# A change to a kernel

A Trainium2 kernel in raw Bass. Each change is traced through the code before it is run; then its result is given, and at the end why.

## The inputs

The reference program's inputs, by name, type and shape:

~~~text
x: float32 [8, 512, 256]
ctx_768: float32 [8, 64, 192]
L0_xattn_ln1_w: float32 [256]
L0_xattn_ln1_b: float32 [256]
L0_xattn_ln2_w: float32 [192]
L0_xattn_ln2_b: float32 [192]
L0_xattn_ln3_w: float32 [256]
L0_xattn_ln3_b: float32 [256]
L0_xattn_Wq: float32 [256, 256]
L0_xattn_Wkv: float32 [192, 512]
L0_xattn_Wproj: float32 [256, 256]
L0_xattn_bproj: float32 [256]
L0_xattn_W1: float32 [256, 1024]
L0_xattn_b1: float32 [1024]
L0_xattn_W2: float32 [1024, 256]
L0_xattn_b2: float32 [256]
L1_xattn_Wq1: float32 [256, 1024]
L1_xattn_Wk1: float32 [256, 1024]
L1_xattn_Wv1: float32 [256, 1024]
L1_xattn_Wo1: float32 [1024, 256]
L1_xattn_bo1: float32 [256]
L1_xattn_Wq2: float32 [256, 1024]
L1_xattn_Wk2: float32 [192, 1024]
L1_xattn_Wv2: float32 [192, 1024]
L1_xattn_Wo2: float32 [1024, 256]
L1_xattn_bo2: float32 [256]
L1_xattn_Wp: float32 [256, 2048]
L1_xattn_bp: float32 [2048]
L1_xattn_Wf: float32 [1024, 256]
L1_xattn_bf: float32 [256]
L1_xattn_g1: float32 [256]
L1_xattn_b1: float32 [256]
L1_xattn_g2: float32 [256]
L1_xattn_b2: float32 [256]
L1_xattn_g3: float32 [256]
L1_xattn_b3: float32 [256]
~~~

## The kernel

This version passes the check below. Parts that the changes do not touch are left out, as marked.

~~~python
import numpy as np
import concourse.bass as bass
# ... lines 3 to 8 stand in the diff
AX = mybir.AxisListType
NB, NT, C, CC, NK, FF = 8, 512, 256, 192, 64, 1024
EPS = 1e-5
P_LN1W, P_LN1B, P_LN2W, P_LN2B, P_LN3W, P_LN3B = 0, 2, 4, 6, 8, 10
P_G1, P_B1, P_G2, P_B2, P_G3, P_B3 = 12, 14, 16, 18, 20, 22
# ... lines 14 to 29 left out
class Line:
    def __init__(self, eng, sem):
        self.eng, self.sem, self.count, self.items, self.seen = eng, sem, 0, [], {}
    def wait(self, *marks):
        for m in marks:
            if m is None:
                continue
            sem, n = m
            if self.seen.get(sem.name, 0) >= n:
                continue
            self.seen[sem.name] = n
            self.items.append((0, self.eng.wait_ge, (sem, n), {}))
    def quiet(self, f, *a, **k):
        self.items.append((0, f, a, k))
    def do(self, f, *a, **k):
        self.items.append((1, f, a, k))
        self.count += 1
        return (self.sem, self.count)
    def last(self):
        return (self.sem, self.count)
# ... lines 50 to 54 left out
class Port:
    def __init__(self, sem):
        self.sem, self.count = sem, 0
    def start(self, line, out, in_):
        line.items.append((16, line.eng.dma_start, (out, in_), {}))
        line.items[-1] = (0, start_dma, (line.eng, out, in_, self.sem), {})
        self.count += 16
        return (self.sem, self.count)
def start_dma(eng, out, in_, sem):
    eng.dma_start(out, in_).then_inc(sem, 16)
def build(nc, x, ctx_in, par, con, bias, wts, out):
    es = ExitStack()
    with es:
        R = es.enter_context(nc.sbuf_tensor("R", [128, NR], FR))
        F = es.enter_context(nc.sbuf_tensor("F", [128, NF], FP))
        PS = es.enter_context(nc.psum_tensor("PS", [128, 4096], FP))
        xs = nc.dram_tensor("xs", [NB, NT, C], FP, kind="Internal").ap()
        sd = nc.dram_tensor("sd", [4, 4096], FP, kind="Internal").ap()
        def sem(n):
            return es.enter_context(nc.semaphore(n))
        pe = Line(nc.tensor, sem("pe_done"))
        act = Line(nc.scalar, sem("act_done"))
        dve = Line(nc.vector, sem("dve_done"))
        pool = Line(nc.gpsimd, sem("pool_done"))
        sp = Line(nc.sync, sem("sp_done"))
        lines = [pe, act, dve, pool, sp]
        pt_x = [Port(sem(f"x_in{i}")) for i in range(4)]
        pt_o = [Port(sem(f"x_out{i}")) for i in range(4)]
        pt_w = [Port(sem(f"w_in{i}")) for i in range(16)]
        pt_c = Port(sem("const_in"))
# ... lines 85 to 89 left out
        def shaped(a, off, dims):
            n = int(np.prod(dims))
            v = a[:, off:off + n]
            names = "abcd"[:len(dims)]
            if len(dims) > 1:
                v = v.rearrange("p (" + " ".join(names) + ") -> p " + " ".join(names),
                                **dict(zip(names, dims)))
            return v
        class Area:
            def __init__(self, a, size, base=0):
                self.a, self.size, self.at, self.base = a, size, base, base
            def take(self, *dims):
                off = self.at
                self.at += int(np.prod(dims))
                assert self.at <= self.size, (self.at, self.size)
                return shaped(self.a, off, dims)
        ra, fa = Area(R, NR), Area(F, NF)
        def pair(*dims):
            return ra.take(*dims), ra.take(*dims)
        def f32(ap):
            return ap.bitcast(FP)
        def bank(i, n=1):
            return PS[:, 512 * i:512 * (i + n)]
        free = [[] for _ in range(8)]
        def barrier():
            marks = [ln.last() for ln in (pe, act, dve, pool)] + [(p.sem, p.count) for p in ports if p.count]
            for ln in lines:
                ln.wait(*marks)
# ... lines 118 to 120 left out
        def one(o, l, r, start, stop, mark=False, share=False):
            f = pe.do if mark else pe.quiet
# ... lines 123 to 127 left out
        def rnd(line, o, i):
            if line is act:
                return act.do(nc.scalar.activation, o, i, ACT.Identity)
            if line is dve:
                return dve.do(nc.vector.tensor_copy, o, i)
            return pool.do(nc.gpsimd.tensor_scalar, o, i, 1.0, 1.0, ALU.mult, ALU.mult)
        def rest(line, o, i, hi):
            return line.do(line.eng.tensor_tensor, o, i, f32(hi), ALU.subtract)
        ident = fa.take(128)
        prm = fa.take(NPAR)
        ve = fa.take(4)
        rstd = fa.take(4)
        mhalf = fa.take(4)
        stt = fa.take(4, 6)
        mv = fa.take(4, 2)
        X = [fa.take(4, C) for _ in range(2)]
        brow = fa.take(C)
# ... lines 145 to 150 stand in the diff
        def view(t, b):
            return t[b].rearrange("(p q) c -> p q c", p=128)
# ... lines 153 to 168 stand in the diff
            for q in range(4):
                m = dve.do(nc.vector.bn_aggr, mv[:, q, :], stt[:, q, :])
            dve.wait(m)
            m = dve.do(nc.vector.tensor_scalar, ve, mv[:, :, 1], EPS, None, ALU.add)
# ... lines 173 to 175 left out
            for q in range(4):
                m = dve.do(nc.vector.tensor_scalar, xt[:, q, 0:n], src[:, q, 0:n], mv[:, q, 0:1],
                           rstd[:, q:q + 1], ALU.subtract, ALU.mult)
            return m
# ... lines 180 to 187 stand in the diff
                for q in range(4):
                    f = pe.do if q == 3 else pe.quiet
                    m = f(nc.tensor.transpose, bank(b0 + k)[:, 128 * q:128 * q + 128],
                          xt[:, q, 128 * k:128 * k + 128], ident)
            act.wait(m)
            for k in range(2):
                ln["b"] = act.do(nc.scalar.activation, xf[:, k, :], bank(b0 + k), ACT.Identity,
                                 scale=prm[:, wcol + k:wcol + k + 1], bias=prm[:, bcol + k:bcol + k + 1])
                free[b0 + k] = [ln["b"]]
        def ln_c(b):
            nh, nl = ns[b % 2]
# ... lines 199 to 235 stand in the diff
            if last:
                store_x(b, dst, x_ready[b])
                x_free[b % len(X)] = x_ready[b]
            return m
        def o_half(W, wk, slots, ready, b, half, bk):
            pe.wait(*free[bk], *ready)
            for q in (2 * half, 2 * half + 1):
                o = bank(bk)[:, 256 * (q % 2):256 * (q % 2) + 256]
                for i, (oh, ol) in enumerate(slots):
                    m = mm3(o, (oh[:, 128 * q:128 * q + 128], ol[:, 128 * q:128 * q + 128]),
                            (W[0][:, wk + i, :], W[1][:, wk + i, :]), i == 0, i == 1, mark=(i == 1))
            xv = X[b % len(X)][:, 2 * half:2 * half + 2, :]
            dve.wait(m, x_ready[b])
            x_ready[b] = dve.do(nc.vector.tensor_tensor, xv,
                                bank(bk).rearrange("p (a c) -> p a c", a=2), xv, ALU.add)
# ... lines 251 to 260 stand in the diff
            KT = pair(2, NT)
            VF = pair(C)
            stage = fa.take(4 * 512)
            self_ = X[2][:, 0:2, :].rearrange("p a b -> p (a b)").rearrange("p (a b) -> p a b", a=4)
            pst = [stage[:, 1024 * i:1024 * i + 1024] for i in range(2)]
            SQ = [fa.take(32) for _ in range(2)]
            SR = [fa.take(32) for _ in range(2)]
            M = fa.take(4, 128)
            OFs, SF, RS = [fa.take(NT) for _ in range(2)], fa.take(NT), fa.take(NT)
            q_s = [pair(NT) for _ in range(3)]
            k_s = [pair(512) for _ in range(3)]
# ... lines 272 to 277 stand in the diff
            pt_c.start(sp, m2f, con[:, K_M2:K_M2 + 256].rearrange("p (a b) -> p a b", a=4))
            m = pt_c.start(sp, self_, con[:, K_S1:K_S1 + 512].rearrange("p (a b) -> p a b", a=4))
# ... lines 280 to 286 stand in the diff
                dve.do(nc.vector.memset, f32(v[1])[:, :, 64:128], 0.0)
            c_ready = rnd(dve, sel, self_)
            z = dve.do(nc.vector.memset, M, 0.0)
            a = stats(cx, CC, cin)
            for k, n in ((0, 128), (1, 64)):
                pe.wait(a)
                for q in range(4):
                    f = pe.do if q == 3 else pe.quiet
                    m = f(nc.tensor.transpose, bank(k)[0:n, 128 * q:128 * q + 128],
                          xt[:, q, 128 * k:128 * k + n], ident)
            act.wait(m)
            for k, n in ((0, 128), (1, 64)):
                m = act.do(nc.scalar.activation, xf[0:n, k, :], bank(k)[0:n, :], ACT.Identity,
                           scale=prm[0:n, P_LN2W + k:P_LN2W + k + 1], bias=prm[0:n, P_LN2B + k:P_LN2B + k + 1])
                dve.wait(m)
                h = rnd(dve, yn[0][0:n, k, :], xf[0:n, k, :])
                dve.wait(h)
                l = rest(dve, yn[1][0:n, k, :], xf[0:n, k, :], yn[0][0:n, k, :])
                dve.wait(l)
                for part in range(2):
# ... lines 307 to 313 stand in the diff
                pe.wait(y, *w["kv"])
                for k, n in ((0, 128), (1, 64)):
                    m = mm3(bank(2 + g), [v[0:n, k, 128 * g:128 * g + 128] for v in Wk],
                            [v[0:n, k, :] for v in yn], k == 0, k == 1, mark=(k == 1))
                act.wait(m)
                h = rnd(act, KT[0][:, g, :], bank(2 + g))
                dve.wait(h)
                kt_ready = rest(dve, KT[1][:, g, :], bank(2 + g), KT[0][:, g, :])
            ln_a(0)
            ln_b(6, P_LN1W, P_LN1B, ln["a"])
            n_ready = {0: ln_c(0)}
            for i in range(6):
                free[i] = [act.last()]
            NU = 2 * NB
            q_rdy, k_rdy, v_rdy, nm_rdy, o_rdy = {}, {}, {}, {}, {}
            s1_done, c_done, d_done = {}, {}, {}
            ex = {"n": 0, "st": [None, None]}
            p_rdy, p_free, pw = {}, {}, {}
            nmr = {"red": None}
            norm = {"of": None, "rs": None, "sq": None}
            vf = {"free": None}
            def A(w_, bk):
                b, g = divmod(w_, 2)
                s = w_ % 3
                pe.wait(n_ready[b], *w["q"], *free[bk])
# ... lines 339 to 343 left out
                act.wait(m, c_done.get(w_ - 3))
# ... lines 345 to 348 left out
            def K(w_):
                b, g = divmod(w_, 2)
                pool.wait(kt_ready, c_ready, c_done.get(w_ - 3))
# ... lines 352 to 356 left out
            def V(b, bk):
                pe.wait(*w["kv"], *free[bk])
# ... lines 359 to 366 left out
            def VM(u):
                pool.wait(vf["rdy"], d_done.get(u - 3))
# ... lines 369 to 383 left out
            def NM(u, bk):
# ... lines 385 to 389 left out
                act.wait(m, c_done.get(u - 1))
# ... lines 391 to 408 left out
            def Ph(t, j, e):
                pool.wait(e, d_done.get((t - 1, j)))
# ... lines 411 to 414 left out
            def D(d, j):
# ... lines 416 to 423 left out
                act.wait(m, norm.get(("m1", d - 1)))
                e1 = act.do(nc.scalar.activation, SF[half, :], bank(bk)[64:128, :], ACT.Identity)
                act.wait(o_rdy.get(d - 2))
                e2 = act.do(nc.scalar.activation, OFs[k][half, :], bank(bk)[0:64, :], ACT.Identity)
                free[bk] = [e2]
                norm["e2", d] = e2
                if j == 1:
                    sp.wait(e1, norm.get(("r", d - 2)))
                    norm["m1", d] = pt_1[k].start(sp, SQ[k], SF[0:128:16, :])
            def N1(d):
                k = d % 2
                dve.wait(norm["m1", d], norm.get(("m2", d - 2)))
                m = dve.do(nc.vector.reciprocal, SR[k], SQ[k])
                norm["r", d] = m
                sp.wait(m)
                norm["m2", d] = m2_ = pt_2[k].start(sp, sd[k].rearrange("(p k) -> p k", k=32), SR[k])
                sp.wait(m2_, norm.get(("mul", d - 1)))
                norm["m3", d] = pt_3[k].start(sp, RS, sd[k].rearrange("(h n) -> h n", h=8).unsqueeze(1)
                                              .to_broadcast([8, 16, NT]))
            def N2(d):
                s, k = d % 4, d % 2
                dve.wait(norm["m3", d], norm["e2", d])
                m = dve.do(nc.vector.tensor_tensor, OFs[k], OFs[k], RS, ALU.mult)
                norm["mul", d] = m
                pool.wait(m, e_done.get(d - 4))
                h = rnd(pool, o_s[s][0], OFs[k])
                pool.wait(h)
# ... lines 451 to 456 stand in the diff
                norm_next = ok(w_) and w_ % 2 == 1 and nb_ < NB
                if ok(t):
                    ex = Cc(t, 0)
# ... lines 460 to 478 left out
                if norm_next:
                    ln_a(nb_)
# ... lines 481 to 491 left out
                if norm_next:
                    ln_b(6, P_LN1W, P_LN1B, ln["a"])
                    n_ready[nb_] = ln_c(nb_)
                if ok(u):
                    VM(u)
                if ok(e) and e % 2 == 1:
                    e_done[e] = e_done[e - 1] = o_proj(Wp, 0, [o_s[(e - 1) % 4], o_s[e % 4]], [o_rdy[e], *w["proj"]],
# ... lines 499 to 517 stand in the diff
            nb = {"n": 0}
            def up(n):
                b, m_ = divmod(n, 8)
                pe.wait(n_ready[b], *w[names[0]])
                bks = []
                for g in range(per):
                    bk = nb["n"] % 4
                    nb["n"] += 1
                    bks.append(bk)
                    c0 = FF * g + 128 * m_
                    pe.wait(*free[bk])
# ... lines 529 to 534 stand in the diff
                if gated:
                    act.wait(m, gfree.get(n - 3))
                    g = act.do(nc.scalar.activation, gf[s], bank(bks[1]), ACT.Gelu,
                               bias=prm[:, P_FBP + 8 + m_:P_FBP + 9 + m_])
                    dve.wait(g, hfree.get(n - 3))
                    h = dve.do(nc.vector.scalar_tensor_tensor, out=hf[s], in0=bank(bks[0]),
                               scalar=prm[:, P_FBP + m_:P_FBP + m_ + 1], in1=gf[s], op0=ALU.add, op1=ALU.mult)
                    gfree[n] = h
                    free[bks[0]], free[bks[1]] = [h], [g]
                else:
                    act.wait(m, hfree.get(n - 3))
                    h = act.do(nc.scalar.activation, hf[s], bank(bks[0]), ACT.Gelu,
                               bias=prm[:, P_FB1 + m_:P_FB1 + m_ + 1])
                    free[bks[0]] = [h]
                pool.wait(h, o_done.get(n - 4))
                hh = rnd(pool, hs[n % 4][0], hf[s])
                dve.wait(hh)
                h_rdy[n] = hfree[n] = rest(dve, hs[n % 4][1], hf[s], hs[n % 4][0])
            def down(n):
# ... lines 554 to 557 left out
                    pe.wait(*free[o0], *free[o0 + 1])
                for q in range(4):
                    o = bank(o0 + q // 2)[:, 256 * (q % 2):256 * (q % 2) + 256]
# ... lines 561 to 567 stand in the diff
                        xv = X[b % len(X)][:, 2 * i:2 * i + 2, :]
                        r = dve.do(nc.vector.tensor_tensor, xv,
                                   bank(o0 + i).rearrange("p (a c) -> p a c", a=2), xv, ALU.add)
                        free[o0 + i] = [r]
                    x_free[b % len(X)] = r
                    store_x(b, dst, r)
            for n in range(N + 2):
                if n < N:
                    up(n)
                    b, m_ = divmod(n, 8)
                    if b + 1 < NB:
                        if m_ == 2:
                            load_x(b + 1, src)
                        if m_ == 4:
                            ln_a(b + 1)
                        if m_ == 6:
                            k = nb["n"] % 4
                            b0 = k if k < 3 else 0
                            ln_b(b0, wcol, bcol, ln["a"])
# ... lines 587 to 595 stand in the diff
            o_s = [pair(NT) for _ in range(2)]
            wk = fa.take(6 * 512)
            pst = [wk[:, 1024 * i:1024 * i + 1024] for i in range(2)]
            OA, OB = wk[:, 2048:2560], wk[:, 2560:3072]
            RS = fa.take(NT)
# ... lines 601 to 609 stand in the diff
                    dve.do(nc.vector.memset, f32(qb[i][h])[low, :], 0.0)
                    k0 = dve.do(nc.vector.memset, f32(kb[i][h])[low, :], 0.0)
            dve.wait(k0)
            for i in range(2):
                for h in range(2):
# ... lines 615 to 623 stand in the diff
            ex = {"n": 0, "st": [None, None]}
            nmr = {"red": None}
            identity = ACT.Identity
            def QK(u, b0, parts):
                b, p = divmod(u, 8)
                i = u % 2
                pe.wait(n_ready[b], *w["q1"], *w["k1"])
                for n in parts:
                    W = (Wq, Wk)[n]
                    pe.wait(*free[b0 + n])
# ... lines 634 to 639 stand in the diff
                            src = bank(b0)[64 * h:64 * h + 64, :]
                            hi = act.do(nc.scalar.activation, qa[i][h][top, :], src, identity)
                            q2 = act.do(nc.scalar.activation, qa[i][h][low, :], src, identity)
                            dve.wait(q2)
                            r = dve.do(nc.vector.tensor_tensor, qb[i][h][top, :], src,
                                       f32(qa[i][h])[top, :], ALU.subtract)
                        q_rdy[u] = [q2, r]
                        free[b0] = [q2, r]
                    else:
                        act.wait(m)
                        for h in range(2):
                            src = bank(b0 + 1)[64 * h:64 * h + 64, :]
                            hi = act.do(nc.scalar.activation, ka[i][h][top, :], src, identity)
                            pool.wait(hi, k0)
                            k2 = rnd(pool, kb[i][h][top, :], f32(ka[i][h])[top, :])
                            dve.wait(hi)
                            r = dve.do(nc.vector.tensor_tensor, ka[i][h][low, :], src,
                                       f32(ka[i][h])[top, :], ALU.subtract)
                        ka_rdy[u], k_rdy[u] = r, [k2, r]
                        free[b0 + 1] = [hi, r]
            def V(u, bk):
# ... lines 661 to 663 left out
                c0 = 128 * p
                pe.wait(n_ready[b], *w["v1"], *free[bk])
                for i in range(2):
                    kt = 2 * half + i
                    o = bank(bk)[:, 256 * i:256 * i + 256]
# ... lines 669 to 674 stand in the diff
                src = bank(bk).rearrange("p (t a e) -> p t a e", t=2, a=2)
                for e in range(2):
                    h = act.do(nc.scalar.activation, v_s[s][0][:, 2 * half:2 * half + 2, :, 128 * e:128 * e + 64],
                               src[:, :, :, 64 * e:64 * e + 64], identity)
                dve.wait(h)
                for e in range(2):
                    r = rest(dve, v_s[s][1][:, 2 * half:2 * half + 2, :, 128 * e:128 * e + 64],
                             src[:, :, :, 64 * e:64 * e + 64],
# ... lines 683 to 685 left out
            def B(u, q, b0):
                i = u % 2
                pe.wait(*q_rdy[u], ka_rdy[u], *free[b0], *free[b0 + 1])
                for h in range(2):
                    m = one(bank(b0 + h), qa[i][h][:, 128 * q:128 * q + 128], ka[i][h], True, True, mark=(h == 1))
                dve.wait(m, nmr["red"], z)
                r = dve.do(nc.vector.tensor_reduce, M[:, q, 0:128:64], bank(b0, 2).rearrange("p (a b) -> p a b", a=2),
                           AX.X, ALU.max)
                free[b0], free[b0 + 1] = [r], [r]
                nmr[q] = r
            def NM(u, bk):
# ... lines 697 to 701 left out
                act.wait(m, c_done.get(u - 2), k0)
# ... lines 703 to 712 left out
            def C2(t, j):
# ... lines 714 to 721 left out
                act.wait(m, ex["st"][n])
# ... lines 723 to 725 left out
            def Pj(t, j, n, e):
                pool.wait(e, p_free.get((t - 1, j)))
                return rnd(pool, P[0][:, j, :], pst[n])
            def Pl(t, j, n, h):
                dve.wait(h)
                l = rest(dve, P[1][:, j, :], pst[n], P[0][:, j, :])
                p_rdy[t, j] = l
                ex["st"][n] = l
            def D(d, j):
# ... lines 735 to 740 left out
                for h in range(2):
                    cs = slice(64 * h, 64 * h + 128)
                    ph, pl = [v[:, j, NT * h:NT * h + NT] for v in P]
                    m = mm3(bank(4 + h), (vh[:, j, i, cs], vl[:, j, i, cs]), (ph, pl), j == 0, j == 3,
                            mark=(h == 1))
                p_free[d, j] = m
                if j == 3:
                    k = d % 2
                    act.wait(m, norm.get(("m1", d - 1)))
                    act.do(nc.scalar.activation, OB[64:65, :], bank(4)[64:65, :], identity)
                    e1 = act.do(nc.scalar.activation, OB[0:1, :], bank(5)[0:1, :], identity)
                    act.wait(o_rdy.get(d - 1))
                    act.do(nc.scalar.activation, OA[0:64, :], bank(4)[0:64, :], identity)
                    e2 = act.do(nc.scalar.activation, OA[64:128, :], bank(5)[64:128, :], identity)
                    free[4] = free[5] = [e2]
                    sp.wait(e1, norm.get(("r", d - 2)))
                    pt_1[k].start(sp, SQ[k][0:64, :], OB[64:65, :])
                    norm["m1", d] = pt_1[k].start(sp, SQ[k][64:128, :], OB[0:1, :])
                    norm["e2"] = e2
            def N1(d):
                k = d % 2
                dve.wait(norm["m1", d], norm.get(("m2", d - 2)))
                m = dve.do(nc.vector.reciprocal, SR[k], SQ[k])
                norm["r", d] = m
                sp.wait(m)
                dr = sd[k]
                m2 = pt_2[k].start(sp, dr[0:1024].rearrange("(p k) -> p k", k=8), SR[k])
                norm["m2", d] = m2
                sp.wait(m2, norm.get(("mul", d - 1)))
                for h in range(2):
                    m3 = pt_3[k].start(sp, RS[64 * h:64 * h + 64, :],
                                       dr[512 * h:512 * h + 512].partition_broadcast(64))
                norm["m3", d] = m3
            def N2(d):
                s = d % 2
                pool.wait(norm["m3", d], norm["e2"])
                m = pool.do(nc.gpsimd.tensor_tensor, OA, OA, RS, ALU.mult)
                norm["mul", d] = m
                pool.wait(m, e_done.get(d - 2))
# ... lines 780 to 790 left out
            for s in range(-1, NU + 4):
                t, u, d = s, s + 1, s - 1
                b, p = divmod(max(t, 0), 8)
                for j in range(4):
# ... lines 795 to 800 left out
                    if late:
                        Pl(*late.pop())
# ... lines 803 to 812 left out
                    if ok(t):
                        late.append((t, j, n, Pj(t, j, n, ex_m)))
                    e = s - 2 if j == 3 else s - 3
                    if j % 2 == 1 and 0 <= e < NU and e % 2 == 1:
# ... lines 817 to 819 left out
                    if ok(u) and j in (1, 2):
                        B(u, 2 * j - 2, 2)
                    if ok(d - 1) and j == 0:
# ... lines 823 to 828 stand in the diff
                if t >= 0 and b + 1 < NB:
                    if p == 3:
# ... lines 831 to 839 stand in the diff
            X.append(fa.take(4, C))
            cT = ns[1]
            stage = fa.take(8 * 512)
            pst = [stage[:, 1024 * i:1024 * i + 1024] for i in range(1)]
            OFs = [stage[:, 1024 * i:1024 * i + 1024].rearrange("p (a b) -> p a b", a=2) for i in (1, 2)]
            RS = stage[:, 3072:4096].rearrange("p (a b) -> p a b", a=2)
            SF = fa.take(NT)
            M = fa.take(4, 128)
            one_head = f32(m4)[:, 0, 0:64:32]
            SQ, SR = [fa.take(16) for _ in range(2)], [fa.take(16) for _ in range(2)]
            q_s = [pair(2, NT) for _ in range(2)]
            k_s = [pair(2, 128) for _ in range(3)]
            v_s = [pair(2, 128) for _ in range(4)]
# ... lines 853 to 892 stand in the diff
            p_rdy, p_free = {}, {}
            pf = {"p": None}
            nmr = {"red": None}
            fl = lambda v: v.rearrange("p a b -> p (a b)")
            def A(w_, i, bk):
# ... lines 898 to 900 left out
                pe.wait(n_ready[b], *w["q2"], *free[bk])
                for k in range(2):
                    m = mm3(bank(bk), [v[:, k, 128 * p:128 * p + 128] for v in Wq],
                            [v[:, k, :] for v in ns[b % 2]], k == 0, k == 1, mark=(k == 1))
                act.wait(m, c_done.get(w_ - 2))
# ... lines 906 to 911 stand in the diff
            def KV(w_):
                b, v4 = divmod(w_, 4)
                s = w_ % 4
                pe.wait(y, *w["v2"], *w["k2"], *free[7])
                for k, n in ((0, 128), (1, 64)):
                    mm3(bank(7)[:, 0:256], [v[0:n, k, b, :, :].rearrange("p a b -> p (a b)") for v in cd],
                        [v[0:n, k, 256 * v4:256 * v4 + 256] for v in Wv], k == 0, k == 1)
                for i in range(2):
                    c0 = 128 * (2 * v4 + i)
# ... lines 921 to 926 stand in the diff
                for (hi, lo), src, used in parts:
                    act.wait(m, c_ready, used)
                    for a in range(2):
                        cols = slice(64 * a, 64 * a + 64)
                        sv = src if src.shape[2] == 64 else src[:, :, cols]
                        g = one_head[:, a:a + 1]
                        h = act.do(nc.scalar.activation, hi[:, :, cols], sv, ACT.Identity, scale=g)
                        jobs.append((lo[:, :, cols], sv, g, f32(hi)[:, :, cols]))
                dve.wait(h)
                for lo, sv, g, hi in jobs:
                    m = dve.do(nc.vector.scalar_tensor_tensor, out=lo, in0=sv, scalar=g, in1=hi,
# ... lines 938 to 940 left out
            def B(u, i):
# ... lines 942 to 947 left out
                r = dve.do(nc.vector.tensor_reduce, M[:, :, 64 * i:64 * i + 64:32],
                           bank(bk).rearrange("p (q h k) -> p q h k", q=4, h=2), AX.X, ALU.max)
                free[bk] = [r]
                nmr["r"] = r
            def NM(u, bk):
# ... lines 953 to 957 left out
                act.wait(m, c_done.get(u - 1))
# ... lines 959 to 972 left out
            def Ph(t, e):
                pool.wait(e, d_done.get(t - 1))
# ... lines 975 to 978 left out
            def D(d):
# ... lines 980 to 984 left out
                act.wait(ms, norm.get(("m1", d - 1)))
                e1 = act.do(nc.scalar.activation, SF, bank(4), ACT.Identity)
                free[4] = [e1]
                sp.wait(e1, norm.get(("r", d - 2)))
                norm["m1", d] = pt_1[k].start(sp, SQ[k], SF[0:128:32, :])
                for i in range(2):
                    pe.wait(*free[2 + i])
                    m = mm3(bank(2 + i), [v[:, i, :] for v in v_s[s]], [v[:, i, :] for v in P], True, True, mark=True)
                    act.wait(m, o_rdy.get(d - 2))
# ... lines 994 to 997 left out
            def N1(d):
                k = d % 2
                dve.wait(norm["m1", d], norm.get(("m2", d - 2)))
                m = dve.do(nc.vector.reciprocal, SR[k], SQ[k])
                norm["r", d] = m
                sp.wait(m)
# ... lines 1004 to 1006 left out
                sp.wait(m2, norm.get(("mul", d - 1)))
# ... lines 1008 to 1011 left out
            def N2(d):
                k = d % 2
                dve.wait(norm["m3", d], norm["e2", d])
                m = dve.do(nc.vector.tensor_tensor, fl(OFs[k]), fl(OFs[k]), fl(RS), ALU.mult)
                norm["mul", d] = m
                pool.wait(m, e_done.get(d - 2))
# ... lines 1018 to 1028 left out
            for s in range(-2, NU + 4):
# ... lines 1030 to 1046 left out
                if ok(w_) and w_ % 4 == 3 and nb_ < NB:
                    ln_b(6, P_G2, P_B2, ln["a"])
                    n_ready[nb_] = ln_c(nb_)
# ... lines 1050 to 1058 left out
                    NM(u, 5)
                if ok(e):
                    E(e, 1)
                if ok(w_) and w_ % 4 == 2 and nb_ < NB:
# ... lines 1063 to 1084 stand in the diff
            sp.play()
        @block.tensor
        def _(e):
            pe.play()
        @block.scalar
        def _(e):
            act.play()
        @block.vector
        def _(e):
            dve.play()
# ... lines 1095 to 1101 stand in the diff
      "o2": "L1_xattn_Wo2", "p": "L1_xattn_Wp", "f": "L1_xattn_Wf"}
_COLS = ["L0_xattn_ln1_w", "L0_xattn_ln1_b", "L0_xattn_ln2_w", "L0_xattn_ln2_b", "L0_xattn_ln3_w",
         "L0_xattn_ln3_b", "L1_xattn_g1", "L1_xattn_b1", "L1_xattn_g2", "L1_xattn_b2", "L1_xattn_g3",
         "L1_xattn_b3", "L0_xattn_b1", "L1_xattn_bp"]
# ... lines 1106 to 1111 left out
def kernel(**inputs):
    import concourse.bacc as _bacc
    from concourse.bass_utils import run_bass_kernel_spmd as _run
    nc = _bacc.Bacc("TRN2", target_bir_lowering=False, num_devices=1)
    a = {k: np.asarray(v) for k, v in inputs.items()}
    arrays = {"x": np.ascontiguousarray(a["x"]), "ctx": np.ascontiguousarray(a["ctx_768"]),
              "par": np.ascontiguousarray(np.concatenate([_columns(a[k]) for k in _COLS], axis=1)),
              "con": constants(),
              "bias": np.ascontiguousarray(np.stack([a[k] for k in _ROWS]))}
    for k, name in _W.items():
# ... lines 1122 to 1128 left out
~~~

## The check

Each version is built for the chip and then run in the instruction-level simulator with its race detector on. The run must end, and the outputs must be finite and agree with the reference within bounds. A version can fail by a data race, a semaphore race, a deadlock, NaN or inf, wrong values, a read of memory that it has not written, or a refusal by the build. The simulator fills memory that was never written with NaN and refuses most reads of bytes that still belong to an earlier tile. The race detector takes semaphore waits and drains, with what follows from them, as order. Queue order serves between TensorE's matmuls and transposes, except in the row-tile case below; on another engine it does not order a compute instruction's write after an earlier compute instruction's read, whatever the distance. It also counts as data races, when nothing orders them, two engines on one PSUM bank and 32-partition quadrant, reads included; two matmuls from different row tiles of one tiling mode into one bank and quadrant; and two Pool instructions in which different Q7 cores both read or both write the same 16 partitions, the cores being counted from each operand's start partition. A wait on an engine's compute instruction covers its earlier compute instructions. Most reads of SBUF or PSUM bytes last written under another tensor's name are refused, padding included.

## Change 1, to the kernel above

~~~diff
--- before.py
+++ after.py
@@ -3,6 +3,7 @@
 from concourse import mybir
 from concourse.alu_op_type import AluOpType as ALU
 from contextlib import ExitStack
+from functools import partial
 FP = mybir.dt.float32
 FR = mybir.dt.float32r
 ACT = mybir.ActivationFunctionType
@@ -145,6 +146,8 @@
         xt = fa.take(4, C)
         xf = xt.rearrange("p a b -> p (a b)").rearrange("p (a b) -> p a b", a=2)
         ns = [pair(2, NT) for _ in range(2)]
+        slot = [ra.take(4096) for _ in range(3)]
+        slot_read = [None] * 4
         c_in = pt_c.start(sp, ident, con[:, K_ID:K_ID + 128])
         c_in = pt_c.start(sp, prm, par)
         k_mh = pool.do(nc.gpsimd.memset, mhalf, -0.5)
@@ -153,16 +156,17 @@
         x_ready = {}
         x_free = [None] * 4
         sto = [None] * 4
+        stored = {}
         def load_x(b, src):
-            sp.wait(x_free[b % len(X)], sto[b % len(X)])
+            sp.wait(x_free[b % len(X)], sto[b % len(X)], stored.get(b))
             x_ready[b] = pt_x[b % len(X)].start(sp, X[b % len(X)], view(src, b))
         def store_x(b, dst, done):
             sp.wait(done)
-            sto[b % len(X)] = pt_o[b % len(X)].start(sp, view(dst, b), X[b % len(X)])
-        ln = {"xt_free": None}
+            stored[b] = sto[b % len(X)] = pt_o[b % len(X)].start(sp, view(dst, b), X[b % len(X)])
+        ln = {"xt_free": [], "bias": None}
         n_free = [None, None]
         def stats(src, n, ready):
-            dve.wait(ready, ln["xt_free"], c_in)
+            dve.wait(ready, *ln["xt_free"], c_in)
             for q in range(4):
                 m = dve.do(nc.vector.bn_stats, stt[:, q, :], src[:, q, 0:n])
             dve.wait(m)
@@ -180,8 +184,8 @@
         def ln_a(b):
             ln["a"] = stats(X[b % len(X)], C, x_ready[b])
             pool.wait(ln["a"], b_in[0])
-            x_ready[b] = pool.do(nc.gpsimd.tensor_tensor, X[b % len(X)], X[b % len(X)],
-                                 brow.unsqueeze(1).to_broadcast([128, 4, C]), ALU.add)
+            ln["bias"] = x_ready[b] = pool.do(nc.gpsimd.tensor_tensor, X[b % len(X)], X[b % len(X)],
+                                              brow.unsqueeze(1).to_broadcast([128, 4, C]), ALU.add)
         def ln_b(b0, wcol, bcol, ready):
             for k in range(2):
                 pe.wait(ready, *free[b0 + k])
@@ -199,37 +203,69 @@
             pool.wait(ln["b"], n_free[b % 2])
             m = rnd(pool, nh, xf)
             pool.wait(m)
-            ln["xt_free"] = rest(pool, nl, xf, nh)
-            return ln["xt_free"]
+            m = rest(pool, nl, xf, nh)
+            ln["xt_free"] = [m]
+            return m
         b_in = [None]
         def take_bias(i):
+            sp.wait(ln["bias"])
             b_in[0] = pt_b.start(sp, brow, bias[i].partition_broadcast(128))
-        def weights(names, stage):
+        w = {}
+        def place(key):
+            at = {"w1": 1, "w2": 2, "q1": 0, "k1": 3, "v1": 1, "o1": 2, "q2": 3, "k2": 0, "v2": 1, "o2": 2, "f": 1}
+            if key == "p":
+                return shaped(slot[0], 0, (2, 2 * FF)), shaped(slot[3], 0, (2, 2 * FF)), (0, 3)
+            if key in at:
+                i, off, n = at[key], 0, 2048
+                dims = (8, C) if key in ("w2", "o1", "o2", "f") else (2, 1024)
+            else:
+                i = 0
+                off, n, dims = {"kv": (0, 1024, (2, 512)), "q": (2048, 512, (2, C)), "proj": (3072, 512, (2, C))}[key]
+            return shaped(slot[i], off, dims), shaped(slot[i], off + n, dims), (i,)
+        def split(key):
+            return place(key)[0:2]
+        def fetch(keys, stage, used):
             n_st = stage.shape[1] // 512
-            used = [None] * n_st
-            jobs = []
-            for key, hi, lo in names:
+            steps = []
+            def step(i, key, hi, lo, src, n, cols, slots):
+                s = i % n_st
+                st = stage[0:n, 512 * s:512 * s + cols]
+                sp.wait(*used[s])
+                m = pt_w[s].start(sp, st, src)
+                dve.wait(m, *[slot_read[j] for j in slots])
+                h = rnd(dve, hi, st)
+                eng = pool if i % 3 == 0 else dve
+                eng.wait(h)
+                m = rest(eng, lo, st, hi)
+                used[s] = [m]
+                marks[key][eng is pool] = m
+                w[key] = list(marks[key].values())
+            marks = {key: {} for key in keys}
+            for key in keys:
+                hi, lo, slots = place(key)
                 src = wts[key]
                 rows, cols = src.shape
                 for k in range((rows + 127) // 128):
                     n = min(128, rows - 128 * k)
                     for c0 in range(0, cols, 512):
-                        w = min(512, cols - c0)
-                        jobs.append((key, hi[0:n, k, c0:c0 + w], lo[0:n, k, c0:c0 + w],
-                                     src[128 * k:128 * k + n, c0:c0 + w], n, w))
-            done = {}
-            for i, (key, hi, lo, src, n, w) in enumerate(jobs):
-                s = i % n_st
-                st = stage[0:n, 512 * s:512 * s + w]
-                sp.wait(used[s])
-                m = pt_w[s].start(sp, st, src)
-                dve.wait(m)
-                h = rnd(dve, hi, st)
-                eng = pool if i % 3 == 0 else dve
-                eng.wait(h)
-                used[s] = rest(eng, lo, st, hi)
-                done.setdefault(key, {})[eng is pool] = used[s]
-            return {k: list(v.values()) for k, v in done.items()}
+                        c1 = min(cols, c0 + 512)
+                        steps.append(partial(step, len(steps), key, hi[0:n, k, c0:c1], lo[0:n, k, c0:c1],
+                                             src[128 * k:128 * k + n, c0:c1], n, c1 - c0, slots))
+            return steps
+        def run(steps):
+            while steps:
+                steps.pop(0)()
+        first_n = {}
+        def opening(bi, wcol, bcol, b0):
+            def rows():
+                take_bias(bi)
+                load_x(0, xs)
+            def norm_a():
+                ln_a(0)
+            def norm_b():
+                ln_b(b0, wcol, bcol, ln["a"])
+                first_n[0] = ln_c(0)
+            return [rows, norm_a, norm_b]
         def o_proj(W, wk, slots, ready, b, last, dst, b0=6):
             for half in range(2):
                 m = o_half(W, wk, slots, ready, b, half, b0 + half)
@@ -251,10 +287,9 @@
             free[bk] = [x_ready[b]]
             return m
         def phase1():
-            Wq, Wk, Wp = pair(2, 256), pair(2, 512), pair(2, 256)
+            Wq, Wk, Wp = split("q"), split("kv"), split("proj")
             sel = ra.take(4, 128)
             yd = pair(2, NB, 2, NK)
-            yn = pair(2, NT)
             X.extend(fa.take(4, C) for _ in range(2))
             m1f = fa.take(8, 64)
             m2f = fa.take(4, 64)
@@ -272,6 +307,7 @@
             v_s = [pair(4, 128) for _ in range(3)]
             nm_s = ra.take(NT)
             P = pair(4, NT)
+            yn = P[0][:, 0:2, :], P[0][:, 2:4, :]
             o_s = [pair(NT) for _ in range(4)]
             take_bias(0)
             pt_c.start(sp, m1f, con[:, K_M1:K_M1 + 512].rearrange("p (a b) -> p a b", a=8))
@@ -280,7 +316,7 @@
             cx = X[1][:, :, 0:CC]
             cin = pt_x[1].start(sp, cx, ctx_in.rearrange("b s c -> (b s) c").rearrange("(q p) c -> p q c", p=128))
             load_x(0, x)
-            w = weights([("kv", *Wk), ("q", *Wq), ("proj", *Wp)], stage)
+            run(fetch(("kv", "q", "proj"), stage, [[] for _ in range(4)]))
             dve.wait(m)
             for v in v_s:
                 rnd(dve, v[0][:, :, 64:128], m2f)
@@ -307,7 +343,7 @@
                     for d in range(2):
                         y = dve.do(nc.vector.tensor_copy, yd[part][0:n, k, :, d, :],
                                    f32(yn[part])[0:n, k, :].rearrange("p (b s) -> p b s", b=NB))
-            ln["xt_free"] = l
+            ln["xt_free"] = [l]
             x_free[1] = a
             x_free[2] = c_ready
             for g in range(2):
@@ -451,6 +487,7 @@
                 o_rdy[d] = rest(pool, o_s[s][1], OFs[k], o_s[s][0])
             ok = lambda v: 0 <= v < NU
             st_free, e_done = [None, None], {}
+            ahead = fetch(("w1", "w2"), fa.take(512), [[]])
             for s in range(-2, NU + 4):
                 t, u, w_, d, e = s, s + 1, s + 2, s - 1, s - 3
                 nb_ = w_ // 2 + 1
@@ -499,19 +536,18 @@
                                                        e // 2, True, xs, 2)
                 if ok(w_) and w_ % 2 == 0 and nb_ < NB:
                     load_x(nb_, x)
-        def mlp(gated, bi, wcol, bcol, names, src, dst):
-            W1 = pair(2, 2 * FF if gated else FF)
-            W2 = pair(8, C)
-            stage = fa.take(6 * 512)
+                if s > 0 and ahead:
+                    ahead.pop(0)()
+                if s == NU - 3:
+                    ahead += opening(1, P_LN3W, P_LN3B, 6)
+            run(ahead)
+        def mlp(gated, wcol, bcol, names, src, dst):
+            W1, W2 = split(names[0]), split(names[1])
             hf = [fa.take(NT) for _ in range(3)]
             gf = [fa.take(NT) for _ in range(3)] if gated else None
             hs = [pair(NT) for _ in range(4)]
-            take_bias(bi)
-            load_x(0, src)
-            w = weights([(names[0], *W1), (names[1], *W2)], stage)
-            ln_a(0)
-            ln_b(0, wcol, bcol, ln["a"])
-            n_ready = {0: ln_c(0)}
+            n_ready = dict(first_n)
+            ahead = [] if gated else fetch(("q1", "k1"), fa.take(1024), [[], []])
             N = 8 * NB
             h_rdy, o_done, hfree, gfree = {}, {}, {}, {}
             per = 2 if gated else 1
@@ -529,6 +565,7 @@
                     for k in range(2):
                         m = mm3(bank(bk), [v[:, k, c0:c0 + 128] for v in W1], [v[:, k, :] for v in ns[b % 2]],
                                 k == 0, k == 1, mark=(k == 1))
+                slot_read[1] = m
                 if m_ == 7:
                     n_free[b % 2] = m
                 s = n % 3
@@ -561,7 +598,7 @@
                     lhs = [v[:, 128 * q:128 * q + 128] for v in hs[n % 4]]
                     m = mm3(o, lhs, [v[:, m_, :] for v in W2], m_ == 0 and q % 2 == 0, m_ == 7,
                             mark=(q == 3), share=True)
-                o_done[n] = m
+                o_done[n] = slot_read[2] = m
                 if m_ == 7:
                     dve.wait(m, x_ready[b])
                     for i in range(2):
@@ -587,9 +624,16 @@
                             n_ready[b + 1] = ln_c(b + 1)
                 if n >= 2:
                     down(n - 2)
+                if 40 < n and ahead:
+                    ahead.pop(0)()
+                if n == 56 and not gated:
+                    run(ahead)
+                    ahead = opening(2, P_G1, P_B1, 4)
+                if n == N and not gated:
+                    run(ahead)
+                    run(fetch(("v1",), fa.take(1024), [[], []]))
         def phase3():
-            Wq, Wk, Wv = pair(2, 1024), pair(2, 1024), pair(2, 1024)
-            Wo = pair(8, C)
+            Wq, Wk, Wv, Wo = split("q1"), split("k1"), split("v1"), split("o1")
             ka, kb, qa, qb = [[[ra.take(NT) for _ in range(2)] for _ in range(2)] for _ in range(4)]
             v_s = [pair(4, 2, 192) for _ in range(2)]
             P = pair(4, 2 * NT)
@@ -601,9 +645,6 @@
             M = fa.take(4, 128)
             SQ, SR = [fa.take(8) for _ in range(2)], [fa.take(8) for _ in range(2)]
             top, low = slice(0, 64), slice(64, 128)
-            take_bias(2)
-            load_x(0, xs)
-            w = weights([("q1", *Wq), ("k1", *Wk), ("v1", *Wv), ("o1", *Wo)], wk)
             z = dve.do(nc.vector.memset, M, 0.0)
             for i in range(2):
                 for h in range(2):
@@ -615,9 +656,9 @@
                     k0 = dve.do(nc.vector.memset, f32(kb[i][h])[64:65, :], 1.0)
                 pool.do(nc.gpsimd.memset, f32(v_s[i][0][:, :, :, 64:128]), 1.0)
                 v0 = pool.do(nc.gpsimd.memset, f32(v_s[i][1][:, :, :, 64:128]), 0.0)
-            ln_a(0)
-            ln_b(6, P_G1, P_B1, ln["a"])
-            n_ready = {0: ln_c(0)}
+            n_ready = dict(first_n)
+            ahead = fetch(("o1",), wk[:, 2048:3072], [[], []])
+            run(ahead)
             NU = 8 * NB
             q_rdy, k_rdy, v_rdy, nm_rdy, o_rdy, norm = {}, {}, {}, {}, {}, {}
             c_done, p_rdy, p_free, e_done, ka_rdy = {}, {}, {}, {}, {}
@@ -634,6 +675,7 @@
                     for k in range(2):
                         m = mm3(bank(b0 + n), [v[:, k, 128 * p:128 * p + 128] for v in W],
                                 [v[:, k, :] for v in ns[b % 2]], k == 0, k == 1, mark=(k == 1))
+                    slot_read[3 * n] = m
                     if n == 0:
                         act.wait(m, c_done.get(u - 2))
                         for h in range(2):
@@ -669,6 +711,7 @@
                     for k in range(2):
                         m = mm3(o, [v[:, k, 128 * kt:128 * kt + 128] for v in ns[b % 2]],
                                 [v[:, k, c0:c0 + 256] for v in Wv], k == 0, k == 1, mark=(k == 1))
+                slot_read[1] = m
                 if p == 6 and half == 1:
                     n_free[b % 2] = m
                 act.wait(m, p_free.get((2 * g - 3, 3)), v0)
@@ -823,6 +866,12 @@
                         N1(d - 1)
                     if ok(d - 1) and j == 2:
                         N2(d - 1)
+                    if s == NU - 1 and j == 0:
+                        ahead = opening(3, P_G2, P_B2, 6)
+                        ahead[1:1] = [*fetch(("k2", "q2", "v2"), xt.rearrange("p a b -> p (a b)"),
+                                             [list(ln["xt_free"]) for _ in range(2)]), context]
+                    elif s >= NU - 1 and ahead:
+                        ahead.pop(0)()
                     if j == 2 and p == 6 and t >= 0 and b + 1 < NB:
                         ln_b(6, P_G1, P_B1, ln["a"])
                         n_ready[b + 1] = ln_c(b + 1)
@@ -831,9 +880,25 @@
                         load_x(b + 1, xs)
                     if p == 4:
                         ln_a(b + 1)
+            run(ahead)
+        def context():
+            cx = xt[:, :, 0:CC]
+            sp.wait(*[m for key in ("k2", "q2", "v2") for m in w[key]])
+            cin = pt_c.start(sp, cx, ctx_in.rearrange("b s c -> (b s) c").rearrange("(q p) c -> p q c", p=128))
+            for k, n in ((0, 128), (1, 64)):
+                pe.wait(cin, *free[6 + k])
+                for q in range(4):
+                    f = pe.do if q == 3 else pe.quiet
+                    m = f(nc.tensor.transpose, bank(6 + k)[0:n, 128 * q:128 * q + 128],
+                          cx[:, q, 128 * k:128 * k + n], ident)
+                act.wait(m, n_free[1])
+                h = rnd(act, ns[1][0][0:n, k, :], bank(6 + k)[0:n, :])
+                dve.wait(h)
+                l = rest(dve, ns[1][1][0:n, k, :], bank(6 + k)[0:n, :], ns[1][0][0:n, k, :])
+                free[6 + k] = [l]
+            ln["xt_free"] = [m]
         def phase4():
-            Wq, Wo = pair(2, 1024), pair(8, C)
-            Wk, Wv = pair(2, 1024), pair(2, 1024)
+            Wq, Wk, Wv, Wo = split("q2"), split("k2"), split("v2"), split("o2")
             cd = pair(2, NB, 2, NK)
             m4 = ra.take(2, 128)
             sel = ra.take(2, 128)
@@ -853,40 +918,22 @@
             nm_s = ra.take(NT)
             P = pair(2, NT)
             o_s = [[pair(NT) for _ in range(2)] for _ in range(2)]
-            take_bias(3)
             pt_c.start(sp, M[:, 0:2, :], con[:, K_M4:K_M4 + 256].rearrange("p (a b) -> p a b", a=2))
             m = pt_c.start(sp, M[:, 2:4, :], con[:, K_S4:K_S4 + 256].rearrange("p (a b) -> p a b", a=2))
-            cx = X[1][:, :, 0:CC]
-            cin = pt_x[1].start(sp, cx, ctx_in.rearrange("b s c -> (b s) c").rearrange("(q p) c -> p q c", p=128))
-            load_x(0, xs)
-            w = weights([("k2", *Wk), ("q2", *Wq), ("v2", *Wv), ("o2", *Wo)], stage)
+            run(fetch(("o2",), stage, [[] for _ in range(8)]))
             dve.wait(m)
             rnd(dve, m4, M[:, 0:2, :])
             c_ready = rnd(dve, sel, M[:, 2:4, :])
             dve.wait(c_ready)
             z = dve.do(nc.vector.memset, M, 0.0)
             for k, n in ((0, 128), (1, 64)):
-                pe.wait(cin)
-                for q in range(4):
-                    f = pe.do if q == 3 else pe.quiet
-                    m = f(nc.tensor.transpose, bank(k)[0:n, 128 * q:128 * q + 128],
-                          cx[:, q, 128 * k:128 * k + n], ident)
-                x_free[1] = m
-                act.wait(m)
-                h = rnd(act, cT[0][0:n, k, :], bank(k)[0:n, :])
-                dve.wait(h)
-                l = rest(dve, cT[1][0:n, k, :], bank(k)[0:n, :], cT[0][0:n, k, :])
-                dve.wait(l)
                 for part in range(2):
                     for dd in range(2):
                         y = dve.do(nc.vector.tensor_copy, cd[part][0:n, k, :, dd, :],
                                    f32(cT[part])[0:n, k, :].rearrange("p (b s) -> p b s", b=NB))
             n_free[1] = y
-            ln_a(0)
-            ln_b(6, P_G2, P_B2, ln["a"])
-            n_ready = {0: ln_c(0)}
-            for i in range(6):
-                free[i] = [act.last(), dve.last()]
+            n_ready = dict(first_n)
+            ahead = []
             NU = 4 * NB
             q_rdy, k_rdy, v_rdy, nm_rdy, o_rdy, norm = {}, {}, {}, {}, {}, {}
             c_done, d_done, e_done = {}, {}, {}
@@ -906,6 +953,7 @@
                 h = rnd(act, q_s[s][0][:, i, :], bank(bk))
                 dve.wait(h)
                 q_rdy[w_] = rest(dve, q_s[s][1][:, i, :], bank(bk), q_s[s][0][:, i, :])
+                slot_read[3] = m
                 free[bk] = [q_rdy[w_]]
                 if v4 == 3 and i == 1:
                     n_free[b % 2] = m
@@ -921,6 +969,7 @@
                     for k, n in ((0, 128), (1, 64)):
                         m = mm3(bank(7)[:, 256 + 64 * i:320 + 64 * i], [v[0:n, k, c0:c0 + 128] for v in Wk],
                                 [v[0:n, k, b, 0, :] for v in cd], k == 0, k == 1, mark=(k == 1))
+                slot_read[0] = slot_read[1] = m
                 parts = [(k_s[w_ % 3], bank(7)[:, 256:384].rearrange("p (i c) -> p i c", i=2), c_done.get(w_ - 3)),
                          (v_s[s], bank(7)[:, 0:256].rearrange("p (i c) -> p i c", i=2), d_done.get(w_ - 4))]
                 jobs = []
@@ -1063,22 +1112,28 @@
                     ln_a(nb_)
                 if ok(w_) and w_ % 4 == 1 and nb_ < NB:
                     load_x(nb_, xs)
+                if w_ == NU:
+                    ahead = opening(4, P_G3, P_B3, 6)
+                    ahead[1:1] = fetch(("p", "f"), fa.take(2048), [[] for _ in range(4)])
+                for _ in range(4):
+                    if ahead:
+                        ahead.pop(0)()
+            run(ahead)
         def phase(k, words, f, *a):
-            with nc.sbuf_tensor(f"R{k}", [128, words], FR) as r, nc.sbuf_tensor(f"F{k}", [128, NALL - words], FP) as g:
+            total = NALL - (4096 if k > 1 else 0)
+            with nc.sbuf_tensor(f"R{k}", [128, words], FR) as r, nc.sbuf_tensor(f"F{k}", [128, total - words], FP) as g:
                 ra.a, ra.at, ra.size = r, 0, words
-                fa.a, fa.at, fa.size = g, 0, NALL - words
+                fa.a, fa.at, fa.size = g, 0, total - words
                 f(*a)
+                print(k, "R", ra.at, "F", fa.at, total)
             barrier()
-            ln["xt_free"] = None
-            n_free[:] = [None, None]
-            x_ready.clear()
-            x_free[:] = sto[:] = [None] * 4
             del X[2:]
-        phase(1, 32500, phase1)
-        phase(2, 14000, mlp, False, 1, P_LN3W, P_LN3B, ("w1", "w2"), xs, xs)
-        phase(3, 41000, phase3)
-        phase(4, 37600, phase4)
-        phase(5, 28000, mlp, True, 4, P_G3, P_B3, ("p", "f"), xs, out)
+        phase(1, 25088, phase1)
+        slot.append(shaped(es.enter_context(nc.sbuf_tensor("W3", [128, 4096], FR)), 0, (4096,)))
+        phase(2, 14000, mlp, False, P_LN3W, P_LN3B, ("w1", "w2"), xs, xs)
+        phase(3, 24700, phase3)
+        phase(4, 20000, phase4)
+        phase(5, 14000, mlp, True, P_G3, P_B3, ("p", "f"), xs, out)
         block = es.enter_context(nc.Block())
         @block.sync
         def _(e):
@@ -1095,7 +1150,7 @@
         @block.gpsimd
         def _(e):
             pool.play()
-NR, NF, NALL = 4096, 3552, 45512
+NR, NF, NALL = 16384, 3552, 33224
 _W = {"kv": "L0_xattn_Wkv", "q": "L0_xattn_Wq", "proj": "L0_xattn_Wproj", "w1": "L0_xattn_W1",
       "w2": "L0_xattn_W2", "q1": "L1_xattn_Wq1", "k1": "L1_xattn_Wk1", "v1": "L1_xattn_Wv1",
       "o1": "L1_xattn_Wo1", "q2": "L1_xattn_Wq2", "k2": "L1_xattn_Wk2", "v2": "L1_xattn_Wv2",
~~~

### Trace

1. The hunks, in order.
 - `partial` is imported.
 - `slot` adds three 4096-word areas in R; `slot_read` is new.
 - `stored` makes `load_x` wait for the store of the same block. `xt_free` becomes a list and `ln["bias"]` is kept.
 - `take_bias` waits on it. `weights` becomes `place`/`fetch`/`run`/`opening`, so that weights and the first LayerNorm of a phase are issued in the phase before.
 - Phase 1: weights in slot 0, `yn` inside `P[0]`, and `w1`, `w2` fetched in its loop.
 - `mlp`: prefetches `q1`, `k1`, `v1`; `opening(2, ..., 4)` uses banks 4 and 5.
 - Phase 3: `o1` is staged in OA/OB; `k2`, `q2`, `v2` and the context are staged in `xt`; `opening(3, ..., 6)`.
 - Phase 4: only `o2` is fetched at the start; the context transposes, `ln_a(0)`, `ln_b` and `ln_c(0)` leave; `p` and `f` are fetched at the end.
 - `phase`: new sizes, W3 as slot 3, and the resets are dropped.

2. Space. R: `ns` is 4096 words, the slots 12288, in all 16384 = NR. The sum 16384+3552+33224 = 53160 words (212640 bytes) equals the old 4096+3552+45512.
 - Phase 1 R: 512+4096+2048+512+3072+3072+3072+512+4096+4096 = 25088, exactly the size given.
 - Phase 1 F: 2048+512+256+2048+128+512+2048+512 = 8064 of 8136.
 - Phase 3 R: 8192+6144+8192+2048 = 24576 of 24700. F: 3072+512+512+32 = 4128 of 4428.
 - Phase 4 R: 18944 of 20000. F: 1024+4096+512+512+64+2048 = 8256 of 9128.
 The printed takes fit.

3. Slot contents. w1 is in slot 1, w2 in 2, q1 in 0, k1 in 3, then v1 in 1, o1 in 2, k2 in 0, q2 in 3, v2 in 1, o2 in 2, p in 0 and 3, f in 1. Could a fetch overwrite weights still in use? `dve.wait(m, *[slot_read[j] for j in slots])` is evaluated when the step is popped. v1 is fetched at n = 64, after `up(63)` set `slot_read[1]`. k2 starts at s = 63, where u = 64 issues no further QK, and q2 after it. p starts at w_ = 32, after the last A and KV. The Pool half waits on h, which follows that wait. Closed. W3 is written before its first read and comes after the barrier.

4. `yn` in `P[0]`. The first P write is `Ph` on Pool, which waits on e. That exp follows PE work later than the KT matmuls, and those waited on y, the last DVE copy reading `yn`. Closed.

5. Phase 1 prefetch. 4+8 = 12 steps are popped at s = 1 to 12; the opening is appended at s = 13 and popped at 14, 15, 16. `load_x(0, xs)` takes X[0] of four; its last user was b = 4, and `stored[0]` orders the read of xs. Does pt_w[0] have two DMAs in flight? The first fetch's last DMA on that port is waited on by DVE, and SP's later `sp.wait(e1, ...)` in `D(0)` depends on later DVE work. Closed.

6. Phase 2 opening. It is set at n = 56 and popped at 57, 58, 59. At n = 57 `down(55)` comes before the pop, so X[0] (b = 6) has its `x_free` and `sto`. Banks 4 and 5 depend on `o0`, whose line is left out.

7. Phase 3. The `o1` stage is OA/OB. Their first ACT write waits for a PE matmul that waited on `p_rdy`, a DVE mark that follows a Pool `Pj`, later than Pool's stage reads. Closed. At s = 63 `xt` is staged under `xt_free`; `context` waits for all marks of k2, q2 and v2 before its DMA into `xt`. Its write of `ns[1]` waits on a transpose issued after every earlier PE read. Closed. 16 steps fit the 19 pops, and `run(ahead)` follows.

8. Phase 4 opening at s = 30: X[0] held b = 6, so its last `E` must already be issued. The definition of e is left out; e = s - 3 would give 27, just in time. Open.

9. Phase 4 start. `run(fetch(("o2",), stage, [[] for _ in range(8)]))` has 8 steps over 8 stage slots. Step 0 reads `stage[0:128, 0:256]` twice: on DVE in `rnd`, then on Pool, since `eng = pool if i % 3 == 0 else dve`. Steps 3 and 6 also use Pool. `pst = [stage[:, 1024 * i:1024 * i + 1024] for i in range(1)]` is the same memory: `pst[0]` is words 0 to 1023. What orders the first exp, an ACT write of `pst[0]`, after Pool's read in step 0?
 - `used[0] = [m]` is waited on by SP only when a slot is reused; 8 steps in 8 slots never reuse one.
 - `w["o2"]` holds the Pool mark, but it is a weight of the output projection, needed only after the exp.
 - `c_ready`, `z` and `y` are DVE marks. DVE never waits on Pool here: in a Pool step DVE issues h and goes on.
 - A waits on `n_ready[0]` and `w["q2"]`, KV on y, `w["v2"]` and `w["k2"]`. All but y are marks from phase 3, which the barrier already covers.

10. What ordered it before? The old code ran `ln_a(0)` and `ln_c(0)` on Pool after `weights`, and `n_ready[0]` was that later Pool mark. PE's A waited on it, so every score and exp came after the Pool stage reads. With `n_ready = dict(first_n)` that mark is older than the reads, and the order went with the removed block.

11. Can another chain replace it? The next LayerNorm is `ln_a(1)` at w_ = 2, s = 0, near the end of the body. The exp of t = 0 belongs to that same trip; if its C call stands above `ln_a`, as C does in phase 1, nothing from the LayerNorm reaches it. `pf["p"]` starts as None, so it gives no wait on the first trip. The lines of B, NM and the exp are partly left out, but the printed parts use DVE, PE and ACT marks. The Trainium skill's architecture overview states that the engines run independently and order each other only through semaphores. A Pool read followed by an ACT write of the same bytes thus has no printed order. In time Pool may finish long before, but the detector counts order, not time.

12. Weighing. Sizes, slots and the prefetches in phases 1 to 3 close. The firm finding is the write of `pst[0]` against Pool's read of the `o2` stage, left unordered when the Pool LayerNorm moved out of phase 4. It does not depend on the schedule. The left-out `o0` and e are only possible faults. The forecast is a data race in phase 4, with values probably still right; a pass would need a Pool wait in a left-out line.

Verdict before the run: it fails with a data race (chance of passing: 22 in 100).

### Result

The version failed with a data race.

~~~text
RaceCondition: Single-core race (core 0)
WRITE(F4) without proper synchronization with prior op READ(F4) which is Pool instruction #898, but this WRITE is only synchronized with Pool instructions through #897.
Prior Instruction I-26042 :  PL TensorTensor wait:S[dve_done]>=1730 out=[dt.float32r@R_set+14336:[[16384, 128], [1, 256]]] in=[dt.float32@F4_set+1024:[[9128, 128], [1, 256]], dt.float32@R_set+12288:[[16384, 128], [1, 256]]] op=AluOpType.subtract  update:S[pool_done]++1
Current Instruction I-18266 : ACT Activation wait:S[pe_done]>=1612 out=[dt.float32@F4_set+1024:[[9128, 128], [1, 1024]]] in=[dt.float32@PS_set:[[4096, 128], [1, 1024]], 0, 0.125, 0] func=ActivationFunctionType.Exp  update:S[act_done]++1
~~~

## Trying a fix

Step 9 found this fault. Pool #898 is step 0's `rest`, reading stage word 0 (`F4_set+1024`) and writing the low half of `o2` at `R_set+14336`. ACT's first exp into `pst[0]` is ordered only through #897. ACT needs the marks in `w["o2"]` before that write.

~~~diff
--- before.py
+++ after.py
@@ -922,4 +922,5 @@
             m = pt_c.start(sp, M[:, 2:4, :], con[:, K_S4:K_S4 + 256].rearrange("p (a b) -> p a b", a=2))
             run(fetch(("o2",), stage, [[] for _ in range(8)]))
+            act.wait(*w["o2"])
             dve.wait(m)
             rnd(dve, m4, M[:, 0:2, :])
~~~

`w["o2"]` holds the Pool mark of step 6, which covers steps 0 and 3, and the DVE mark of step 7. ACT then writes neither `pst[0]` nor `OFs` before the stage reads end, and the DMA into `RS` follows ACT work. The fetch steps need no phase 4 ACT work, so no cycle arises, and no space changes. The main risk is a hidden second fault: the opening at s = 30 reloads X[0], and the definition of e is left out. Chance of passing: 77 in 100.

The patched version passed the check.

The run confirms that order from Pool's stage reads to the first exp was the missing piece, and that nothing it hid shows; the patched version was not run on a chip. The wait cures the fault and keeps every prefetch. It is broader than the first exp needs: ACT's first phase 4 work, which does not touch `stage`, is now held until all 8 steps of `o2` end, so that overlap is given up.

## Why change 1 failed

Before the change Pool ran `ln_a(0)` and `ln_c(0)` after the weights, and PE's A waited on that `n_ready[0]`, which covered the earlier stage reads. `dict(first_n)` supplies a mark from phase 3 instead. For the bytes of `pst[0]` the old code had a second order as well: its 20 jobs reused the 8 stage slots, Pool last read slots 0 and 1 in job 9, and SP waited on that read before job 17, whose DVE work `c_ready` follows. With 8 steps in 8 slots that order is gone too, which step 10 does not mention.

The deciding rule is the check's: semaphore waits and drains, with what follows from them, must order conflicting accesses of two engines. The Trainium skill's architecture overview says that unsynchronised access to one memory is a real hazard. So a chip is exposed too, though Pool probably finishes long before the first Exp (not run).

The trace in hindsight. The forecast was right. Steps 9 and 10 decided it: the first named the Pool read, the write of `pst[0]` and the stage slots that are never reused, and the second gave the lost order. Both hold.

Steps 6, 8 and 11 rested in part on left-out lines, as did step 7 for D's wait. The patched version leaves the code of steps 6, 7 and 8 as it was and passes, which settles those doubts for the check. The race message settles step 11: no left-out wait ordered Pool #898 before the exp.

To carry over. When a prologue moves to an earlier phase, list each wait that its last instruction gave to later work, and check whether a staging buffer that is reused as scratch still has its other-engine reads ordered before the first overwrite.
